# A change to a kernel

A Trainium2 kernel in raw Bass. Each change is traced through the code before it is run; then its result is given, and at the end why.

## The inputs

From the reference program:

~~~python
kernel_name = 'mk_adaln_ffn_d2_seqx_r4_9e93fd'
~~~

The reference program's inputs, by name, type and shape:

~~~text
x: float32 [32, 64, 1024]
cond_128: float32 [32, 128]
fside_S_0: float32 [64]
L0_cond_W0: float32 [128, 128]
L0_cond_b0: float32 [128]
L0_cond_W1: float32 [128, 128]
L0_cond_b1: float32 [128]
L0_cond_W2: float32 [128, 8]
L0_cond_b2: float32 [8]
L0_cond_weight: float32 [8, 64, 64, 1]
L0_cond_bias_k: float32 [8, 64]
L0_ffn_gate: float32 [8, 16]
L0_ffn_kernel: float32 [1024, 1024]
L0_ffn_bias: float32 [1024]
L0_ffn_lora_A: float32 [16, 32, 1024]
L0_ffn_lora_B: float32 [16, 1024, 32]
L0_ffn_lora_A_shared: float32 [32, 1024]
L0_ffn_lora_B_shared: float32 [1024, 32]
L1_cond_weight: float32 [64, 16, 9]
L1_cond_c_weight: float32 [64, 128]
L1_ffn_w12: float32 [2048, 1024]
L1_ffn_b12: float32 [2048]
L1_ffn_w3: float32 [1024, 1024]
L1_ffn_b3: float32 [1024]
~~~

## The kernel

This version passes the check below. Parts that the changes do not touch are left out, as marked.

~~~python
import numpy as np
import concourse.bass as bass
from concourse import mybir
from contextlib import ExitStack
F32 = mybir.dt.float32
F32R = mybir.dt.float32r
ALU = mybir.AluOpType
ACT = mybir.ActivationFunctionType
AX = mybir.AxisListType
P = 128
NB, NC, NL = 32, 64, 1024
ROWS = NB * NC
TILES = ROWS // P
KT = NL // P
HALF = 512
NE, ND = 8, 128
NG, ROWS_G = 8, ROWS // 8
TG = ROWS_G // P
NLORA, RANK = 16, 32
# ... lines 20 to 22 left out
PH, BLK = 8, NL // 8
CG, GRP, TAPS = 16, 4, 9
PAD = TAPS // 2
RB = ROWS // HALF
NJ = NL // P
def layered_kernel(nc, x, cond, fside, c0_w0, c0_b0, c0_w1, c0_b1, c0_w2, c0_b2, c0_weight, c0_bias_k,
                   f0_gate, f0_kernel, f0_bias, lora_a, lora_b, lora_a_s, lora_b_s,
                   c1_weight, c1_c_weight, w12, b12, w3, b3, out):
    ds = bass.ds
    x_rows = x.rearrange("b c l -> (b c) l")
    out_rows = out.rearrange("b c l -> (b c) l")
    x1_dram = nc.dram_tensor("x1_scratch", [ROWS, PH * (BLK + 1)], F32).ap()
# ... lines 35 to 40 stand in the diff
        BASE = -(-nc.sbuf_base // 64) * 64
        def at(name, shape, kb, dt=F32):
            return nc.alloc_sbuf_tensor_at(name, shape, dt, offset=BASE + int(kb * 1024))
        def sem(name):
            return ctx.enter_context(nc.semaphore(name))
        wk_hi = at("wk_hi", [P, KT, NL], 0, F32R)
        wk_lo = at("wk_lo", [P, KT, NL], 32, F32R)
        NA = (NG + 1) * RANK
        la_hi = at("la_hi", [P, KT, NA], 64, F32R)
        la_lo = at("la_lo", [P, KT, NA], 73, F32R)
        la_g = [at(f"la_g{s}", [P, KT, P], 82 + 4 * s, F32R) for s in range(2)]
# ... lines 52 to 55 left out
        HB = 4 * (BLK + 1)
        def blocks(tile):
            return tile[:, :, 0:HB].rearrange("p h (q b) -> p h q b", b=BLK + 1)[:, :, :, 0:BLK]
        def slots(tile):
            return tile[:, :, :].rearrange("p h e -> p (h e)")[:, 0:2 * HB]
# ... lines 61 to 71 left out
        b12_s = at("b12_s", [P, 2, NJ], 198.75)
        b1_j = at("b1_j", [P, 1], 198.875)
        gate_e = at("gate_e", [P, NG, R8], 199)
        raw = [at(f"raw{s}", [P, NL], k) for s, k in enumerate((199.75, 203.75, 90, 140))]
# ... lines 76 to 98 left out
        fside_s = tiny("fside_s", [NB, NC])
        yb_c, cb_c = tiny("yb_c", [NB, NC]), tiny("cb_c", [NB, NC])
        h1_s, h2_s = tiny("h1_s", [P, NB]), tiny("h2_s", [P, NB])
# ... lines 102 to 104 left out
        b0_s, b1_s, b2_s = tiny("b0_s", [P, 1]), tiny("b1_s", [P, 1]), tiny("b2_s", [NB, NE])
        lg, ex, att = tiny("lg", [NB, NE]), tiny("ex", [NB, NE]), tiny("att", [NB, NE, NPART])
        nmax, esum, rsum = tiny("nmax", [NB, 1]), tiny("esum", [NB, 1]), tiny("rsum", [NB, 1])
# ... lines 108 to 127 stand in the diff
        cond_in = sem("cond_in")
        mlp_in = sem("mlp_in")
        biask_in = sem("biask_in")
        small_in = sem("small_in")
        gate_in, la_in, las_in = sem("gate_in"), sem("la_in"), sem("las_in")
        expert_in, fbias_in, b12_in = sem("expert_in"), sem("fbias_in"), sem("b12_in")
        raw_in = [sem(f"raw_in{s}") for s in range(4)]
        raw_free = sem("raw_free")
        w_in = [sem(f"w_in{s}") for s in range(2)]
        w_free = sem("w_free")
# ... lines 138 to 177 left out
        conv_mm = sem("conv_mm")
        c_taken = sem("c_taken")
        c_hi_made = sem("c_hi_made")
        c_lo_made = sem("c_lo_made")
        turned = sem("turned")
        w_hi_made, w_lo_made = sem("w_hi_made"), sem("w_lo_made")
        g1_mm = sem("g1_mm")
        g2_mm = sem("g2_mm")
        b1_made = sem("b1_made")
        silu_made = sem("silu_made")
        h_made = sem("h_made")
# ... lines 189 to 200 stand in the diff
        POOL_WK = (0, 1, 2)
        def raw_of(k):
            return k if k < RAW_LBS else k + 1
# ... lines 204 to 208 left out
        lb_raw = [at(f"lb_raw{s}", [P, NL], 144.25 + 4 * s) for s in range(2)] + [raw[(RAW_LB + c) % 4] for c in range(2)]
        LB_FIRST, LB_NEXT = 96, 48
        W12_USES = 2 * NJ
# ... lines 212 to 221 left out
        def _(sp):
            def load_raw(n, src, rows=P):
                if n >= 4:
                    wait_slot(sp, n - 4)
                sp.dma_start(raw[n % 4][0:rows, :], src).then_inc(raw_in[n % 4], 16)
# ... lines 227 to 307 left out
            def rows_of_x1(i, first=False):
                for k in range(4):
# ... lines 310 to 314 left out
                    if not first:
# ... lines 316 to 318 left out
                        load_lb(0, group_lb(i * 2 + 2), 0)
                sp.wait_ge(u_mm, i * 4 + 8)
                load_lb(1, group_lb(i * 2 + 3), 0)
# ... lines 322 to 328 stand in the diff
                    dst = raw[s][32 * q:32 * q + 32, :].rearrange("b (m l) -> b m l", m=4)
                    sp.dma_start(dst, src(q)).then_inc(w_in[s], 16)
            def load_w12(j):
                for half in range(2):
                    if isinstance(j, int):
                        load_w(half, lambda q: w12_v[half, j, :, :, 256 * q:256 * q + 256])
                    else:
                        sp.wait_ge(w_free, j * 2 + half - 1)
                        load_w(half, lambda q: w12_v[half, ds(j, 1), :, :, 256 * q:256 * q + 256]
                               .rearrange("a b m l -> (a b) m l"))
            def load_w3(c):
                sp.wait_ge(w_free, W12_USES + c - 1)
                load_w(c % 2, lambda q: w3_v[c, :, :, 256 * q:256 * q + 256])
            def load_x8(t):
                s = t % 6
                if t >= 6:
                    sp.wait_ge(conv_mm, 2 * (t - 6) + 2)
# ... lines 346 to 352 left out
            def load_c_bias(half):
                rows = slice(half * ROWS // 2, (half + 1) * ROWS // 2)
                sp.dma_start(c_bias[:, rows], bias_dram[1, rows].partition_broadcast(P)).then_inc(c_bias_loaded[half], 16)
# ... lines 356 to 358 left out
            sp.wait_ge(y_mm, 2 * TILES)
            sp.wait_ge(xb_made, TILES)
# ... lines 361 to 364 left out
            store_x1(TILES - 2, 0, TILES + 1)
            store_x1(TILES - 1, 1, TILES + 2)
            load_c_bias(1)
            for s in range(2):
                sp.wait_ge(x1_stored[s], 144 * TILES // 2)
            for t in range(4, TILES):
                load_x8(t)
            def store_h(j, rb):
# ... lines 373 to 423 stand in the diff
            pool.wait_ge(consts_made, 1)
            pool.affine_select(out=ident[:, :], in_=ident[:, :], compare_op=ALU.not_equal, fill=1.0,
                               base=0, pattern=[[-1, P]], channel_multiplier=1).then_inc(consts_made, 1)
# ... lines 427 to 432 left out
            for dst, src in ((cw_raw[:, :], c1_c_weight), (w9_raw[:, :, :], c1_weight),
                             (fside_s[:, :], fside.partition_broadcast(NB))):
                pool.dma_start(dst, src).then_inc(small_in, 16)
# ... lines 436 to 442 left out
            for k in POOL_WK:
                pool.wait_ge(wk_hi_made, k + 1)
                pool.tensor_tensor(wk_lo[:, k, :], raw[k % 4][:, :], wk_hi[:, k, :], ALU.subtract).then_inc(wk_lo_pool, 1)
            pool.wait_ge(lbs_made, 1)
            pool.tensor_tensor(lbs_c[1][:, :].bitcast(F32R), lbs_t[:, :], lbs_c[0][:, :], ALU.subtract).then_inc(lbs_made, 1)
# ... lines 448 to 456 left out
            def x_plus_bias(slot, s):
                pool.tensor_tensor(blocks(x1_t[s]), x_in[slot][:, :].rearrange("p (b h q) -> p h q b", h=2, q=4), fb_v,
                                   ALU.add).then_inc(xb_made, 1)
            pool.wait_ge(fbias_in, 16)
            pool.wait_ge(lb_turned, 2)
            for s in range(2):
                pads = x1_t[s][:, :, :].rearrange("p h e -> p (h e)")
                pool.memset(pads[:, 0:HB].rearrange("p (q b) -> p q b", b=BLK + 1)[:, :, BLK:], 0.0).then_inc(pads_made, 1)
                pool.memset(pads[:, HB:2 * HB].rearrange("p (q b) -> p q b", b=BLK + 1)[:, :, 0:1], 0.0).then_inc(pads_made, 1)
# ... lines 466 to 468 left out
            with pool.Fori(0, 3) as i:
# ... lines 470 to 475 left out
                    pool.wait_ge(x_loaded[(k + 2) % 4], i * 16 + (16 if k < 2 else 32))
                    x_plus_bias((k + 2) % 4, k % 2)
            for t in range(TILES - 4, TILES - 2):
# ... lines 479 to 496 stand in the diff
            act.sem_inc(silu_made, 1)
            act.dma_start(w0_s[:, :], c0_w0).then_inc(cond_in, 16)
            with nc.allow_non_contiguous_dma(reason="a few columns of small arrays"):
                act.dma_start(b0_s[:, :], c0_b0.rearrange("(p a) -> p a", a=1)).then_inc(cond_in, 16)
                act.dma_start(b1_s[:, :], c0_b1.rearrange("(p a) -> p a", a=1)).then_inc(mlp_in, 16)
                act.dma_start(b2_s[:, :], c0_b2.partition_broadcast(NB)).then_inc(mlp_in, 16)
# ... lines 503 to 505 left out
            def la_hi_part(n):
                act.wait_ge(lora_mm, n + 1)
                act.activation(la_hi[:, 2 * n:2 * n + 2, 0:NG * RANK],
                               bank(LA_BANKS[n]).rearrange("p (a c) -> p a c", a=2), ACT.Copy).then_inc(la_hi_made, 1)
# ... lines 510 to 517 left out
            def wk_hi_part(k):
                n = raw_of(k)
                act.wait_ge(raw_in[n % 4], 16 * (n // 4 + 1))
                act.activation(wk_hi[:, k, :], raw[n % 4][:, :], ACT.Copy).then_inc(wk_hi_made, 1)
# ... lines 522 to 535 left out
            act.activation(mix[NC:, :, NC:].rearrange("p t (c o) -> p t c o", c=4), mix_result(1), ACT.Copy).then_inc(mix_made, 1)
# ... lines 537 to 539 left out
            act.activation(la_hi[:, :, NG * RANK:], bank(3)[:, 0:KT * RANK].rearrange("p (k r) -> p k r", r=RANK),
                           ACT.Copy).then_inc(las_hi_made, 1)
# ... lines 542 to 547 left out
            act.activation(lbs_c[0][:, :].bitcast(F32R), lbs_t[:, :], ACT.Copy).then_inc(lbs_made, 1)
# ... lines 549 to 553 left out
            for half in range(2):
                last = act.activation(taps[:, :, half, :].rearrange("p g (q o) -> p g q o", q=PH),
                                      bank(6 + half).rearrange("p (q g o) -> p g q o", q=PH, g=GRP), ACT.Copy)
            last.then_inc(taps_made, 1)
            wk_hi_part(6)
            act.wait_ge(lbs_stored, 32)
            lb_hi_part(0)
            lb_hi_part(1)
# ... lines 562 to 568 stand in the diff
                for k in range(2, 6):
                    split_y(i * 4 + k, (k // 2) % 2, k % 2)
            for k in range(2, 4):
                split_y(TILES - 4 + k, 1, k % 2)
            def w12_hi_part(j, s, first=False):
                for half in range(2):
                    act.wait_ge(turned, j * 2 + half + 1)
                    if half == 0 and not first:
                        act.wait_ge(g2_mm, j * 4)
                    act.activation(w12_hi[s][:, half, :, :].rearrange("p q m -> p (q m)"), w_t[half][:, :],
                                   ACT.Copy).then_inc(w_hi_made, 1)
            def c_hi_parts(i):
                for k in range(8):
                    act.wait_ge(c_taken, i * 8 + k + 9)
                    act.activation(c_hi[:, ds(i, 1), :, k * NC:(k + 1) * NC].rearrange("p a q (g o) -> p (a q) g o", g=GRP),
                                   c_f[k % 4][:, :].rearrange("p (g q o) -> p q g o", g=GRP, q=PH),
                                   ACT.Copy).then_inc(c_hi_made, 1)
            with act.Fori(0, 3) as i:
# ... lines 587 to 589 left out
            def silu(j, rb):
                if rb == 0:
                    act.wait_ge(silu_made, j * 4 + 1)
                    act.activation(b1_j[:, :], b12_s[:, 0, ds(j, 1)], ACT.Copy).then_inc(b1_made, 1)
                    act.wait_ge(b1_made, j + 1)
# ... lines 595 to 608 stand in the diff
                    silu(j, 0)
                    w12_hi_part(i * 2 + k + 1, 1 - k)
                    for rb in range(1, RB):
                        silu(j, rb)
            silu(6, 0)
            w12_hi_part(7, 1)
# ... lines 615 to 639 stand in the diff
            def link(ins):
                steps[0] += 1
                ins.then_inc(setup_chain, 1)
                dve.wait_ge(setup_chain, steps[0])
# ... lines 644 to 650 stand in the diff
                link(dve.tensor_tensor(m[:, :], src[:, 0:w], src[:, w:2 * w], ALU.add))
            dve.wait_ge(cond_t, 1)
            dve.tensor_copy(emb_t[:, :], bank(0)[:, 0:NB]).then_inc(emb_taken, 1)
# ... lines 654 to 658 left out
            def la_lo_part(n):
                dve.wait_ge(la_hi_made, n + 1)
                dve.tensor_tensor(la_lo[:, 2 * n:2 * n + 2, 0:NG * RANK], bank(LA_BANKS[n]).rearrange("p (a c) -> p a c", a=2),
                                  la_hi[:, 2 * n:2 * n + 2, 0:NG * RANK], ALU.subtract).then_inc(lora_taken, 1)
            def wk_lo_part(k):
                dve.wait_ge(wk_hi_made, k + 1)
                dve.tensor_tensor(wk_lo[:, k, :], raw[raw_of(k) % 4][:, :], wk_hi[:, k, :], ALU.subtract).then_inc(wk_lo_made, 1)
                dve.wait_ge(wk_lo_made, k + 1 - len(POOL_WK))
                dve.sem_inc(raw_free, 1)
# ... lines 668 to 711 left out
            def take_z(g, s, first=False):
# ... lines 713 to 718 left out
                for top in (0, 2 * RANK):
                    a, b = slice(top, top + RANK), slice(top + RANK, top + 2 * RANK)
                    dve.tensor_tensor(z_2[s][a, :], z[a, :], z_1[s][a, :], ALU.subtract)
                    last = dve.tensor_copy(z_2[s][b, :], z_1[s][a, :])
# ... lines 723 to 728 left out
            def turn_lora_b(c):
                dve.wait_ge(lb_in[c], 64)
                src = lb_raw[c][:, :].rearrange("p (n q k r) -> p k q n r", n=4, q=PH, k=OCT)
                for k in range(OCT):
                    last = dve.transpose(lb_t[:, k, c], src[:, k])
# ... lines 734 to 801 left out
            def turn(n_in, s, value, half, n_free):
                dve.wait_ge(w_in[s], value)
                if n_free is not None:
                    dve.wait_ge(w_lo_made, n_free)
                dve.transpose(w_t[half][:, :].rearrange("p (q m b) -> p q m b", q=PH, m=4),
                              raw[s][:, :].rearrange("p (m a q) -> p q m a", m=4, q=PH)).then_inc(turned, 1)
                dve.wait_ge(turned, n_in)
                dve.sem_inc(w_free, 1)
            def turn_w12(j, first=False):
                for half in range(2):
                    turn(j * 2 + half + 1, half, j * 64 + 64, half, None if first else j * 2 + half - 1)
            def w12_lo_part(j, s):
                for half in range(2):
                    dve.wait_ge(w_hi_made, j * 2 + half + 1)
# ... lines 816 to 827 stand in the diff
                                  c_f[k % 4][:, :].rearrange("p (g q o) -> p q g o", g=GRP, q=PH),
                                  c_hi[:, ds(i, 1), :, k * NC:(k + 1) * NC].rearrange("p a q (g o) -> p (a q) g o", g=GRP),
                                  ALU.subtract).then_inc(c_lo_made, 1)
            def take_c(i):
                for k in range(8):
                    b = i * 8 + k
                    dve.wait_ge(conv_mm, b + 1)
                    dve.wait_ge(c_lo_made, b + 1)
                    dve.tensor_tensor(c_f[k % 4][:, :].rearrange("p (g q o) -> p g q o", g=GRP, q=PH),
                                      bank(k).rearrange("p (g q o) -> p g q o", g=GRP, q=PH),
                                      c_bias[:, ds(b * NC, NC)].rearrange("p (g o) -> p g o", g=GRP)
                                      .unsqueeze(2).to_broadcast([P, GRP, PH, CG]), ALU.add).then_inc(c_taken, 1)
# ... lines 840 to 842 left out
            dve.wait_ge(xb_made, TILES)
            dve.wait_ge(u_mm, TILES + 4)
# ... lines 845 to 852 left out
            for s in range(2):
                dve.wait_ge(x1_stored[s], 144 * TILES // 2)
            def hidden(j, rb):
                dve.wait_ge(g2_mm, j * 4 + rb + 5)
                dve.wait_ge(silu_made, j * 4 + rb + 2)
                if not (isinstance(j, int) and j == 0):
# ... lines 859 to 926 stand in the diff
                for n, (l, r) in enumerate(((l_hi, r_hi), (l_hi, r_lo), (l_lo, r_hi))):
                    for dst, src in zip(o, r):
                        ins = mm(dst, l, src, first and n == 0, last and n == 2)
                return ins
            def la_result(n):
                dst = bank(LA_BANKS[n])
                for a in range(2):
                    cols = dst[:, a * ROWS_G:(a + 1) * ROWS_G].rearrange("p (g k r) -> p k g r", k=OCT, r=R8)
                    for k in range(OCT):
                        c0 = (2 * n + a) * P
                        last = mm(cols[:, k], la_raw[:, k, c0:c0 + P], gate_e[:, :, :].rearrange("p g r -> p (g r)"),
                                  True, True)
                last.then_inc(lora_mm, 1)
            pe.wait_ge(consts_made, 2)
            pe.wait_ge(cond_in, 48)
            pe.transpose(bank(0)[:, 0:NB], emb_s[:, :], ident[0:NB, 0:NB]).then_inc(cond_t, 1)
# ... lines 943 to 951 left out
            mm(bank(0)[0:NB, 128:136], h2_s[:, :], w2_s[:, :], True, True).then_inc(lg_mm, 1)
# ... lines 953 to 964 left out
            for q in range(4):
                pe.wait_ge(part_taken, q + 1)
                for o in range(OC):
                    last = pe.transpose(bank(4 + q)[:, o * P:(o + 1) * P],
                                        mix_t[:, OC * q + o, :, :].rearrange("p d i -> p (d i)"), ident[:, :])
                last.then_inc(mix_mm, 1)
            def small_turns():
# ... lines 972 to 975 left out
                for k in range(KT):
                    last = pe.transpose(bank(3)[:, k * RANK:(k + 1) * RANK], las_raw[:, k * P:(k + 1) * P],
# ... lines 978 to 982 left out
            def turn_taps():
                pe.wait_ge(wpad_made, 1)
                pe.wait_ge(lora_taken, 4)
                for half in range(2):
                    for q in range(PH):
                        k0 = 8 + 8 * half - q
                        last = pe.transpose(bank(6 + half)[:, q * NC:(q + 1) * NC],
                                            wpad[:, k0:k0 + PH, :].rearrange("o k c -> o (k c)"), ident[0:NC, 0:NC])
                last.then_inc(taps_mm, 1)
            def lb_result_mm(n):
# ... lines 993 to 997 left out
                dst = bank(LB_BANKS[n])
                for odd in range(2):
                    src = lb_t[:, 2 * (n % 2) + odd, 2 * (n // 2):2 * (n // 2) + 2].rearrange("p c q b -> p (c q b)")
                    last = mm(dst[64 * odd:64 * odd + 64, :], gate_e[:, :, :].rearrange("p g r -> p (g r)"), src,
                              True, True)
                last.then_inc(lora_mm, 1)
            def y_tile(t, slot, loaded, first=False):
                pe.wait_ge(x_loaded[slot], loaded)
                for h in range(2):
                    if not first:
                        pe.wait_ge(y_taken, t * 2 + h - 1)
                    for k in range(4):
                        c0 = (4 * h + k) * P
                        last = mm(bank(h)[:, k * P:(k + 1) * P], x_in[slot][:, c0:c0 + P],
                                  mix[:, ds(t, 1), :].rearrange("p a r -> p (a r)"), True, True)
                    last.then_inc(y_mm, 1)
            def z_group(g, s, first=False):
# ... lines 1015 to 1018 left out
                dst = bank(6)[:, 0:ROWS_G]
                for k in range(KT):
                    mm(dst, la_g[s][:, k, :], y_hi[s][:, :, k, :], k == 0, False)
                    last = mm(dst, la_g[s][:, k, :], y_lo[s][:, :, k, :], False, k == KT - 1)
                last.then_inc(z_mm, 1)
            def u_step(k, s, a):
                dst = [bank(2 + 2 * a), bank(3 + 2 * a)]
# ... lines 1026 to 1029 left out
            def u_tile(t, s, a, lb_value):
                pe.wait_ge(y_lo_made, t * 2 + 2)
                pe.wait_ge(x1_made, t + 1)
                for k in range(KT):
                    dst = u_step(k, s, a)
# ... lines 1035 to 1037 left out
            def u_lora(dst, t, s, a, g):
                pe.wait_ge(z_taken, g + 1)
                rows = slice(a * P, (a + 1) * P)
                for z, b in ((z_1, lb_1), (z_2, lb_2)):
                    for half in range(2):
                        last = mm(dst[half], z[s][:, rows], b[s][:, half * HALF:(half + 1) * HALF], False, b is lb_2)
# ... lines 1044 to 1071 left out
            for k in range(3, 5):
                dst, dst1 = first_u(0, k), first_u(1, k)
            turn_taps()
            for k in range(5, 7):
                dst, dst1 = first_u(0, k), first_u(1, k)
# ... lines 1077 to 1080 left out
            dst, dst1 = first_u(0, 7), first_u(1, 7)
# ... lines 1082 to 1110 left out
            def convolve(b):
# ... lines 1112 to 1116 left out
                pe.wait_ge(c_taken, b + 1)
                for g in range(GRP):
                    src, dst = x8[t % 6][:, (b % 2) * GRP + g, :], bank(b % 8)[:, g * P:(g + 1) * P]
                    mm(dst, src[:, 0:BLK], taps[:, g, 0, :], True, False)
                    last = mm(dst, src[:, 1:BLK + 1], taps[:, g, 1, :], False, True)
                last.then_inc(conv_mm, 1)
            pe.wait_ge(y_taken, 2 * TILES)
            for b in range(NB):
                convolve(b)
            def gate_step(j, s, first=False):
                pe.wait_ge(w_lo_made, j * 2 + 2)
                for rb in range(RB):
                    if first:
                        pe.wait_ge(c_lo_made, 8 * (rb + 1) + 4)
                        pe.wait_ge(c_taken, NB - 8 + 2 * (rb + 1) + 8)
                    pe.wait_ge(h_made, j * 4 + rb + 1)
                    for half, done in ((0, g1_mm), (1, g2_mm)):
                        for q in range(PH):
                            last = products([bank(2 * rb + half)], w12_hi[s][:, half, q, :], w12_lo[s][:, half, q, :],
                                            [c_hi[:, rb, q, :]], [c_lo[:, rb, q, :]], q == 0, q == PH - 1)
                        last.then_inc(done, 1)
            gate_step(0, 0, True)
            gate_step(1, 1)
# ... lines 1140 to 1161 stand in the diff
        'L1_ffn_w12', 'L1_ffn_b12', 'L1_ffn_w3', 'L1_ffn_b3']
def kernel(**inputs):
    import concourse.bacc as bacc
# ... lines 1165 to 1167 left out
    for name in _INS:
        a = np.ascontiguousarray(inputs[name])
        arrays[f"in_{name}"] = a
        args.append(nc.dram_tensor(f"in_{name}", a.shape, mybir.dt.from_np(a.dtype), kind="ExternalInput").ap())
# ... lines 1172 to 1175 left out
~~~

## The check

Each version is built for the chip and then run in the instruction-level simulator with its race detector on. The run must end, and the outputs must be finite and agree with the reference within bounds. A version can fail by a data race, a semaphore race, a deadlock, NaN or inf, wrong values, a read of memory that it has not written, or a refusal by the build. The simulator fills memory that was never written with NaN and refuses most reads of bytes that still belong to an earlier tile.

## Change 1, to the kernel above

~~~diff
--- before.py
+++ after.py
@@ -35,6 +35,7 @@
     x8_dram = nc.dram_tensor("x8_scratch", [PH, CG, NB * GRP, BLK + 1], F32).ap()
     h_dram = nc.dram_tensor("h_scratch", [NJ, P, ROWS], F32).ap()
     lb_dram = nc.dram_tensor("lora_b_scratch", [NG + 1, 2, RANK, NL], F32).ap()
+    r_dram = nc.dram_tensor("r_scratch", [ROWS, NL], F32).ap()
     bias_dram = nc.dram_tensor("bias_scratch", [2, ROWS], F32).ap()
     ctx = ExitStack()
     with ctx:
@@ -108,20 +109,36 @@
         c_hi = at("c_hi", [P, RB, PH, HALF], 0, F32R)
         c_lo = at("c_lo", [P, RB, PH, HALF], 64, F32R)
         x8 = [at(f"x8_{s}", [P, 2 * GRP, BLK + 1], 128 + 4.03125 * s) for s in range(6)]
-        c_f = [at(f"c_f{s}", [P, HALF], k) for s, k in enumerate((160.25, 162.25, 164.25, 194.25))]
+        c_f = [at(f"c_f{s}", [P, HALF], k) for s, k in enumerate((160.25, 162.25, 164.25, 194.5))]
         w_t = [at(f"w_t{s}", [P, NL], 152.25 + 4 * s) for s in range(2)]
         w12_hi = [at("w12_hi0", [P, 2, PH, P], 166.25, F32R), at("w12_hi1", [P, 2, PH, P], 128, F32R)]
         w12_lo = [at("w12_lo0", [P, 2, PH, P], 174.25, F32R), at("w12_lo1", [P, 2, PH, P], 136, F32R)]
         silu_s = [at(f"silu_s{s}", [P, HALF], 144.25 + 2 * s) for s in range(2)]
         h_s = [at(f"h_s{s}", [P, HALF], k) for s, k in enumerate((148.25, 150.25, 160.25, 162.25))]
-        w3_hi = [at("w3_hi0", [P, NJ, HALF], 166.25, F32R), at("w3_hi1", [P, NJ, HALF], 32, F32R)]
-        w3_lo = [at("w3_lo0", [P, NJ, HALF], 182.25, F32R), at("w3_lo1", [P, NJ, HALF], 96, F32R)]
-        h_in = [at(f"h_in{s}", [P, NJ, P], 4 * s) for s in range(2)]
-        h_hi = [at(f"h_hi{s}", [P, NJ, P], 8 + 4 * s, F32R) for s in range(2)]
-        h_lo = [at(f"h_lo{s}", [P, NJ, P], 64 + 4 * s, F32R) for s in range(2)]
-        x1_in = [at(f"x1_in{s}", [P, 2, HB + 1], 72 + 4.0625 * s) for s in range(2)]
-        res = [at(f"res{s}", [P, NL], 16 + 4 * s) for s in range(2)]
-        b3_s = at("b3_s", [P, NL], 24)
+        x1_in = at("x1_in", [P, 2, HB + 1], 182.25)
+        r_t = at("r_t", [P, NL], 186.3125)
+        b3_s = at("b3_s", [P, NL], 190.3125)
+        QH = KT // 2
+        UNITS = TILES // 2
+        w3_n1 = at("w3_n1", [P, NJ, HALF], 182.25)
+        w3_n2 = at("w3_n2", [P, NJ, HALF], 166.25)
+        def w3_slot(name, lo_kb, hi_kb, whole=None):
+            return (at(f"{name}_f", [P, QH, HALF], lo_kb)[:, :, :] if whole is None else whole,
+                    at(f"{name}_hi", [P, QH, HALF], hi_kb, F32R), at(f"{name}_lo", [P, QH, HALF], lo_kb, F32R))
+        B11 = w3_slot("w3_b11", 182.25, 64, w3_n1[:, 0:QH, :])
+        B21 = w3_slot("w3_b21", 190.25, 72, w3_n1[:, QH:, :])
+        B12 = w3_n2[:, 0:QH, :]
+        B22 = w3_slot("w3_b22", 174.25, 96, w3_n2[:, QH:, :])
+        T1, T2 = w3_slot("w3_t1", 0, 80), w3_slot("w3_t2", 8, 88)
+        T3, T4 = w3_slot("w3_t3", 16, 32), w3_slot("w3_t4", 24, 40)
+        h_f = [at(f"h_f{s}", [P, NJ, 2, P], (166.25, 112)[s]) for s in range(2)]
+        h_lo = [at(f"h_lo{s}", [P, NJ, 2, P], (166.25, 112)[s], F32R) for s in range(2)]
+        hs_f = [at(f"hs_f{s}", [P, 4, QH, P], (104, 120)[s]) for s in range(2)]
+        hs_lo = [at(f"hs_lo{s}", [P, 4, QH, P], (104, 120)[s], F32R) for s in range(2)]
+        h_hi0 = [at(f"h_hi0{s}", [P, NJ, P], (199.75, 136)[s], F32R) for s in range(2)]
+        h_hi1 = [at(f"h_hi1{s}", [P, QH, P], (203.75, 140)[s], F32R) for s in range(2)]
+        hs_hi = [at(f"hs_hi{s}", [P, 4, QH, P], (152.25, 128)[s], F32R) for s in range(2)]
+        res = [at(f"res{s}", [P, 2, NL], 48 + 8 * s) for s in range(2)]
         ps = ctx.enter_context(nc.psum_tensor("ps", [P, 8 * HALF], F32))
         def bank(n, k=1):
             return ps[:, n * HALF:(n + k) * HALF]
@@ -189,12 +206,15 @@
         h_stored = [sem(f"h_stored{s}") for s in range(RB)]
         b3_in = sem("b3_in")
         h_loaded = [sem(f"h_loaded{s}") for s in range(2)]
-        x1_loaded = [sem(f"x1_loaded{s}") for s in range(2)]
+        x1_loaded, r_made, r_stored = sem("x1_loaded"), sem("r_made"), sem("r_stored")
+        w3_hi_made, w3_lo_made, w3_sum_made = sem("w3_hi_made"), sem("w3_lo_made"), sem("w3_sum_made")
+        hs_made = sem("hs_made")
         h_hi_made, h_lo_made = sem("h_hi_made"), sem("h_lo_made")
-        res_made = sem("res_made")
+        res_loaded = [sem(f"res_loaded{s}") for s in range(2)]
         o_mm = sem("o_mm")
         out_made = sem("out_made")
         out_stored = [sem(f"out_stored{s}") for s in range(2)]
+        OUT_BANK = {"x": 0, "y": 2, "w": 4}
         N_LORA = 8
         LA_BANKS, LB_BANKS = (4, 5, 6, 7), (7, 6, 7, 6)
         RAW_LBS, RAW_LB = 4, KT + 1
@@ -322,7 +342,7 @@
             rows_of_x1(0, True)
             with sp.Fori(1, 3) as i:
                 rows_of_x1(i)
-            w12_v = w12.rearrange("(h m b j) l -> h j b m l", h=2, m=4, b=32, j=NJ)
+            w12_v = w12.rearrange("(h m j b) l -> h j b m l", h=2, m=4, j=NJ, b=32)
             w3_v = w3.rearrange("(c m b) l -> c b m l", c=NJ, m=4, b=32)
             def load_w(s, src):
                 for q in range(4):
@@ -373,51 +393,79 @@
                 sp.wait_ge(h_made, j * 4 + rb + 5)
                 sp.dma_start(h_dram[ds(j, 1), :, rb * HALF:(rb + 1) * HALF].rearrange("a p r -> (a p) r"),
                              h_s[rb][:, :]).then_inc(h_stored[rb], 16)
-            with sp.Fori(0, NJ - 1) as j:
+            def load_x1(t):
+                sp.wait_ge(r_made, t + 1)
+                sp.dma_start(slots(x1_in), x1_dram[ds(t * P, P), :]).then_inc(x1_loaded, 16)
+            def store_r(t):
+                sp.wait_ge(r_made, t + 2)
+                sp.dma_start(r_dram[ds(t * P, P), :], r_t[:, :]).then_inc(r_stored, 16)
+            sp.wait_ge(conv_mm, NB)
+            sp.dma_start(b3_s[:, :], b3.partition_broadcast(P)).then_inc(b3_in, 16)
+            sp.wait_ge(c_taken, NB + 8)
+            with sp.Fori(0, 4) as j:
+                load_w12(j + 1)
+                for rb in range(RB):
+                    load_x1(j * 4 + rb)
+                    store_h(j, rb)
+                    store_r(j * 4 + rb)
+            with sp.Fori(4, NJ - 2) as j:
                 load_w12(j + 1)
                 for rb in range(RB):
                     store_h(j, rb)
-            def load_h(t, s):
-                sp.dma_start(h_in[s][:, :, :], h_dram[:, :, ds(t * P, P)].rearrange("j p r -> p j r")).then_inc(h_loaded[s], 16)
-            def load_x1(t, s):
-                sp.dma_start(slots(x1_in[s]), x1_dram[ds(t * P, P), :]).then_inc(x1_loaded[s], 16)
+            load_w12(NJ - 1)
+            store_h(NJ - 2, 0)
             load_w3(0)
             load_w3(1)
-            store_h(NJ - 1, 0)
+            store_h(NJ - 2, 1)
             load_w3(2)
             load_w3(3)
-            sp.wait_ge(g2_mm, 4 * NJ + 1)
+            store_h(NJ - 2, 2)
+            store_h(NJ - 2, 3)
+            for c in range(4, 8):
+                load_w3(c)
+            def load_h(u, s):
+                sp.dma_start(h_f[s][:, :, :, :].rearrange("p j t r -> p j (t r)"),
+                             h_dram[:, :, ds(u * 2 * P, 2 * P)].rearrange("j p r -> p j r")).then_inc(h_loaded[s], 16)
+            def load_res(u, s):
+                for a in range(2):
+                    sp.dma_start(res[s][:, a, :], r_dram[ds(u * 2 * P + a * P, P), :]).then_inc(res_loaded[s], 16)
+            store_h(NJ - 1, 0)
+            store_h(NJ - 1, 1)
             sp.wait_ge(h_stored[0], 16 * NJ)
+            sp.wait_ge(w3_sum_made, 4)
             load_h(0, 0)
-            load_x1(0, 0)
+            store_h(NJ - 1, 2)
+            sp.wait_ge(r_stored, 16 * TILES)
+            sp.wait_ge(g2_mm, 4 * NJ + 4)
+            load_res(0, 0)
+            store_h(NJ - 1, 3)
             load_h(1, 1)
-            store_h(NJ - 1, 1)
-            load_w3(4)
-            load_w3(5)
-            sp.wait_ge(g2_mm, 4 * NJ + 2)
-            load_x1(1, 1)
-            sp.dma_start(b3_s[:, :], b3.partition_broadcast(P)).then_inc(b3_in, 16)
-            store_h(NJ - 1, 2)
-            load_w3(6)
-            load_w3(7)
-            store_h(NJ - 1, 3)
+            load_res(1, 1)
             for rb in range(1, RB):
                 sp.wait_ge(h_stored[rb], 16 * NJ)
-            def store_out(t, s, made, cols=slice(0, NL)):
+            def store_block(u, s, a, half, made):
                 sp.wait_ge(out_made, made)
-                sp.dma_start(out_rows[ds(t * P, P), cols], res[s][:, cols]).then_inc(out_stored[s], 16)
-            with sp.Fori(1, TILES // 2) as i:
+                cols = slice(half * HALF, (half + 1) * HALF)
+                sp.dma_start(out_rows[ds(u * 2 * P + a * P, P), cols], res[s][:, a, cols]).then_inc(out_stored[s], 16)
+            def store_tile(u, s, a, made):
+                sp.wait_ge(out_made, made)
+                sp.dma_start(out_rows[ds(u * 2 * P + a * P, P), :], res[s][:, a, :]).then_inc(out_stored[s], 16)
+            def rows_of_out(u, s, last=False):
+                store_tile(u, s, 0, u * 7 + 6)
+                store_tile(u, s, 1, u * 7 + 7)
+                if not last:
+                    sp.wait_ge(o_mm, u * 7 + 7)
+                    load_h(u + 2, s)
+                    sp.wait_ge(out_stored[s], (u - s) * 16 + 32)
+                    load_res(u + 2, s)
+            with sp.Fori(0, UNITS // 2 - 1) as i:
                 for s in range(2):
-                    sp.wait_ge(h_lo_made, i * 2 + s - 1)
-                    load_h(i * 2 + s, s)
-                    sp.wait_ge(res_made, i * 2 + s - 1)
-                    load_x1(i * 2 + s, s)
-                    store_out(i * 2 + s - 2, s, i * 4 + 2 * s + 2)
-            store_out(TILES - 2, 0, 2 * TILES + 2)
-            for half in range(2):
-                store_out(TILES - 1, 1, 2 * TILES + 3 + half, slice(half * HALF, (half + 1) * HALF))
-            sp.wait_ge(out_stored[0], 16 * TILES // 2)
-            sp.wait_ge(out_stored[1], 16 * TILES // 2 + 16)
+                    rows_of_out(i * 2 + s, s)
+            rows_of_out(UNITS - 2, 0, True)
+            for a, half, n in ((0, 0, 2), (1, 1, 5), (0, 1, 6), (1, 0, 7)):
+                store_block(UNITS - 1, 1, a, half, 7 * (UNITS - 1) + n)
+            sp.wait_ge(out_stored[0], 16 * UNITS)
+            sp.wait_ge(out_stored[1], 16 * (UNITS + 2))
         @block.gpsimd
         def _(pool):
             pool.memset(ident[:, :], 0.0).then_inc(consts_made, 1)
@@ -479,18 +527,6 @@
                 pool.wait_ge(x1_stored[t % 2], 144 * (t // 2 + 1))
                 pool.wait_ge(x_loaded[(t + 2) % 4], 16 * ((t + 2) // 4 + 1))
                 x_plus_bias((t + 2) % 4, t % 2)
-            pool.wait_ge(b3_in, 16)
-            def residual(s, loaded, free):
-                pool.wait_ge(x1_loaded[s], loaded)
-                if free is not None:
-                    pool.wait_ge(out_stored[s], free)
-                pool.tensor_tensor(res[s][:, :].rearrange("p (b h q) -> p h q b", h=2, q=4), blocks(x1_in[s]),
-                                   b3_s[:, :].rearrange("p (b h q) -> p h q b", h=2, q=4), ALU.add).then_inc(res_made, 1)
-            for s in range(2):
-                residual(s, 16, None)
-            with pool.Fori(0, TILES // 2 - 1) as i:
-                for s in range(2):
-                    residual(s, i * 16 + 32, i * 16 + 16)
         @block.scalar
         def _(act):
             act.sem_inc(c_taken, 8)
@@ -562,7 +598,10 @@
             wk_hi_part(7)
             with nc.allow_non_contiguous_dma(reason="a few columns of small arrays"):
                 act.dma_start(f_bias[:, :], f0_bias.partition_broadcast(P)).then_inc(fbias_in, 16)
-                act.dma_start(b12_s[:, :, :], b12.rearrange("(h p j) -> p h j", h=2, j=NJ)).then_inc(b12_in, 16)
+                for m in range(4):
+                    for h in range(2):
+                        act.dma_start(b12_s[32 * m:32 * m + 32, h, :],
+                                      b12.rearrange("(h m j b) -> h m b j", h=2, m=4, j=NJ)[h, m]).then_inc(b12_in, 16)
             lb_hi_part(2)
             lb_hi_part(3)
             with act.Fori(0, 3) as i:
@@ -595,14 +634,11 @@
                 act.wait_ge(g1_mm, j * 4 + rb + 1)
                 act.wait_ge(h_made, j * 4 + rb + 3)
                 act.activation(silu_s[rb % 2][:, :], bank(2 * rb), ACT.Silu, bias=b1_j[:, :]).then_inc(silu_made, 1)
-            def w3_hi_part(c):
-                half, col = c // 4, (c % 4) * P
-                act.wait_ge(turned, W12_USES + c + 1)
-                act.activation(w3_hi[half][:, :, col:col + P], w_t[c % 2][:, :].rearrange("p (j n) -> p j n", j=NJ),
-                               ACT.Copy).then_inc(w_hi_made, 1)
+            def w3_hi_part(operand):
+                act.activation(operand[1][:, :, :], operand[0], ACT.Copy).then_inc(w3_hi_made, 1)
             act.wait_ge(c_lo_made, NB + 4)
             act.wait_ge(conv_mm, NB)
-            act.wait_ge(b12_in, 16)
+            act.wait_ge(b12_in, 16 * 8)
             with act.Fori(0, 3) as i:
                 for k in range(2):
                     j = i * 2 + k
@@ -615,25 +651,39 @@
             for rb in range(1, RB):
                 silu(6, rb)
             silu(7, 0)
-            w3_hi_part(0)
-            w3_hi_part(1)
+            act.wait_ge(g2_mm, 4 * NJ + 1)
+            w3_hi_part(B11)
+            w3_hi_part(B21)
             silu(7, 1)
-            w3_hi_part(2)
-            w3_hi_part(3)
-            def h_hi_part(t, s, loaded):
+            act.wait_ge(g2_mm, 4 * NJ + 2)
+            act.wait_ge(w3_sum_made, 2)
+            w3_hi_part(T1)
+            w3_hi_part(T2)
+            def h_hi_part(u, s, loaded):
                 act.wait_ge(h_loaded[s], loaded)
-                act.wait_ge(o_mm, t * 2 + 2)
-                act.activation(h_hi[s][:, :, :], h_in[s][:, :, :], ACT.Copy).then_inc(h_hi_made, 1)
+                act.activation(h_hi0[s][:, :, :], h_f[s][:, :, 0, :], ACT.Copy).then_inc(h_hi_made, 1)
+                act.activation(h_hi1[s][:, :, :], h_f[s][:, QH:, 1, :], ACT.Copy).then_inc(h_hi_made, 1)
+            def hs_hi_part(u, s):
+                act.wait_ge(hs_made, u * 4 + 4)
+                for n in range(2):
+                    act.activation(hs_hi[s][:, 2 * n:2 * n + 2, :, :], hs_f[s][:, 2 * n:2 * n + 2, :, :], ACT.Copy).then_inc(h_hi_made, 1)
+            act.wait_ge(turned, W12_USES + 8)
+            silu(7, 2)
             h_hi_part(0, 0, 16)
-            silu(7, 2)
+            act.wait_ge(g2_mm, 4 * NJ + 3)
+            w3_hi_part(B22)
+            act.wait_ge(w3_sum_made, 4)
+            w3_hi_part(T3)
+            w3_hi_part(T4)
+            hs_hi_part(0, 0)
+            silu(7, 3)
+            act.wait_ge(g2_mm, 4 * NJ + 4)
             h_hi_part(1, 1, 16)
-            act.wait_ge(g2_mm, 4 * NJ + 3)
-            for c in range(4, 8):
-                w3_hi_part(c)
-            silu(7, 3)
-            with act.Fori(1, TILES // 2) as i:
+            hs_hi_part(1, 1)
+            with act.Fori(1, UNITS // 2) as i:
                 for s in range(2):
                     h_hi_part(i * 2 + s, s, i * 16 + 16)
+                    hs_hi_part(i * 2 + s, s)
         @block.vector
         def _(dve):
             steps = [0]
@@ -644,7 +694,7 @@
             dve.sem_inc(x1_made, 2)
             dve.sem_inc(c_lo_made, 4)
             dve.sem_inc(h_made, 4)
-            dve.sem_inc(out_made, 4)
+            dve.sem_inc(r_made, 1)
             dve.wait_ge(consts_made, 2)
             for n, m in enumerate(m_r):
                 src, w = (m_r[n - 1] if n else ident), m.shape[1]
@@ -816,12 +866,19 @@
                     dve.tensor_tensor(w12_lo[s][:, half, :, :].rearrange("p q m -> p (q m)"), w_t[half][:, :],
                                       w12_hi[s][:, half, :, :].rearrange("p q m -> p (q m)"), ALU.subtract).then_inc(w_lo_made, 1)
             def turn_w3(c):
-                turn(W12_USES + c + 1, c % 2, 64 * (NJ + c // 2 + 1), c % 2, W12_USES + c - 1)
-            def w3_lo_part(c):
-                half, col = c // 4, (c % 4) * P
-                dve.wait_ge(w_hi_made, W12_USES + c + 1)
-                dve.tensor_tensor(w3_lo[half][:, :, col:col + P], w_t[c % 2][:, :].rearrange("p (j n) -> p j n", j=NJ),
-                                  w3_hi[half][:, :, col:col + P], ALU.subtract).then_inc(w_lo_made, 1)
+                dst = (w3_n1, w3_n2)[c // 4]
+                dve.wait_ge(w_in[c % 2], 64 * (NJ + c // 2 + 1))
+                dve.transpose(dst[:, :, (c % 4) * P:(c % 4 + 1) * P].rearrange("p q (m b) -> p q m b", m=4),
+                              raw[c % 2][:, :].rearrange("p (m q a) -> p q m a", m=4, q=NJ)).then_inc(turned, 1)
+                dve.wait_ge(turned, W12_USES + c + 1)
+                dve.sem_inc(w_free, 1)
+            def w3_sum(dst, a, b, n):
+                dve.tensor_tensor(dst[0], a, b, ALU.subtract).then_inc(w3_sum_made, 1)
+                dve.wait_ge(w3_sum_made, n)
+            def w3_lo_part(operand, n):
+                dve.wait_ge(w3_hi_made, n)
+                dve.tensor_tensor(operand[2][:, :, :], operand[0], operand[1][:, :, :],
+                                  ALU.subtract).then_inc(w3_lo_made, 1)
             def c_lo_part(i, k):
                 dve.wait_ge(c_hi_made, i * 8 + k + 1)
                 dve.tensor_tensor(c_lo[:, ds(i, 1), :, k * NC:(k + 1) * NC].rearrange("p a q (g o) -> p (a q) g o", g=GRP),
@@ -859,68 +916,133 @@
                     dve.wait_ge(h_stored[rb], j * 16)
                 dve.scalar_tensor_tensor(out=h_s[rb][:, :], in0=bank(2 * rb + 1), scalar=b12_s[:, 1, ds(j, 1)],
                                          in1=silu_s[rb % 2][:, :], op0=ALU.add, op1=ALU.mult).then_inc(h_made, 1)
-            dve.wait_ge(b12_in, 16)
+            dve.wait_ge(b12_in, 16 * 8)
             dve.wait_ge(c_lo_made, NB + 4)
-            def gate_steps(i):
+            def residual(j, rb):
+                dve.wait_ge(x1_loaded, (j * 4 + rb) * 16 + 16)
+                if not (isinstance(j, int) and j == 0 and rb == 0):
+                    dve.wait_ge(r_stored, (j * 4 + rb) * 16)
+                dve.tensor_tensor(r_t[:, :].rearrange("p (b h q) -> p h q b", h=2, q=4), blocks(x1_in),
+                                  b3_s[:, :].rearrange("p (b h q) -> p h q b", h=2, q=4), ALU.add).then_inc(r_made, 1)
+            def gate_steps(i, with_residual):
                 for k in range(2):
                     j = i * 2 + k
                     hidden(j, 0)
                     turn_w12(j + 1)
+                    if with_residual:
+                        residual(j, 0)
                     hidden(j, 1)
                     w12_lo_part(j + 1, 1 - k)
-                    hidden(j, 2)
-                    hidden(j, 3)
-            gate_steps(0)
-            with dve.Fori(1, 3) as i:
-                gate_steps(i)
+                    if with_residual:
+                        residual(j, 1)
+                    for rb in range(2, RB):
+                        hidden(j, rb)
+                        if with_residual:
+                            residual(j, rb)
+            dve.wait_ge(b3_in, 16)
+            gate_steps(0, True)
+            gate_steps(1, True)
+            gate_steps(2, False)
+            dve.wait_ge(r_stored, 16 * TILES)
             hidden(6, 0)
             turn_w12(7)
             hidden(6, 1)
             w12_lo_part(7, 1)
-            hidden(6, 2)
-            hidden(6, 3)
-            def h_lo_part(t, s):
-                dve.wait_ge(h_hi_made, t + 1)
-                dve.tensor_tensor(h_lo[s][:, :, :], h_in[s][:, :, :], h_hi[s][:, :, :], ALU.subtract).then_inc(h_lo_made, 1)
-            def take_out(t, s):
-                dve.wait_ge(res_made, t + 1)
-                for half in range(2):
-                    dve.wait_ge(o_mm, t * 2 + half + 5)
-                    cols = slice(half * HALF, (half + 1) * HALF)
-                    dve.tensor_tensor(res[s][:, cols], bank(2 * s + half), res[s][:, cols], ALU.add).then_inc(out_made, 1)
-            hidden(7, 0)
             turn_w3(0)
             turn_w3(1)
-            w3_lo_part(0)
-            w3_lo_part(1)
-            hidden(7, 1)
+            hidden(6, 2)
             turn_w3(2)
             turn_w3(3)
-            w3_lo_part(2)
-            w3_lo_part(3)
-            turn_w3(4)
-            turn_w3(5)
-            h_lo_part(0, 0)
+            hidden(6, 3)
+            for c in range(4, 8):
+                turn_w3(c)
+            def h_sums(u, s):
+                a11, a12 = h_f[s][:, 0:QH, 0, :], h_f[s][:, QH:, 0, :]
+                a21, a22 = h_f[s][:, 0:QH, 1, :], h_f[s][:, QH:, 1, :]
+                s1, s2, s3, s4 = [hs_f[s][:, n] for n in range(4)]
+                dve.tensor_tensor(s1, a21, a22, ALU.add).then_inc(hs_made, 1)
+                dve.tensor_tensor(s3, a11, a21, ALU.subtract).then_inc(hs_made, 1)
+                dve.wait_ge(hs_made, u * 4 + 1)
+                dve.tensor_tensor(s2, s1, a11, ALU.subtract).then_inc(hs_made, 1)
+                dve.wait_ge(hs_made, u * 4 + 3)
+                dve.tensor_tensor(s4, a12, s2, ALU.subtract).then_inc(hs_made, 1)
+            def h_lo_tile0(u, s):
+                dve.wait_ge(hs_made, u * 4 + 4)
+                dve.wait_ge(h_hi_made, u * 4 + 1)
+                dve.tensor_tensor(h_lo[s][:, :, 0, :], h_f[s][:, :, 0, :], h_hi0[s][:, :, :], ALU.subtract).then_inc(h_lo_made, 1)
+            def h_lo_tile1(u, s):
+                dve.wait_ge(h_hi_made, u * 4 + 2)
+                dve.tensor_tensor(h_lo[s][:, QH:, 1, :], h_f[s][:, QH:, 1, :], h_hi1[s][:, :, :], ALU.subtract).then_inc(h_lo_made, 1)
+            def h_lo_sums(u, s, n):
+                dve.wait_ge(h_hi_made, u * 4 + 3 + n)
+                part = slice(2 * n, 2 * n + 2)
+                dve.tensor_tensor(hs_lo[s][:, part, :, :], hs_f[s][:, part, :, :], hs_hi[s][:, part, :, :],
+                                  ALU.subtract).then_inc(h_lo_made, 1)
+            ADDS = (("x", 0, 0), ("w", 0, 0), ("x", 0, 1), ("y", 1, 1), ("x", 1, 1), ("y", 0, 1), ("x", 1, 0))
+            PARTIAL = {1: 0, 4: 3, 5: 2}
+            def add(u, s, n, loaded=None):
+                b, a, half = ADDS[n]
+                if n == 0:
+                    dve.wait_ge(res_loaded[s], loaded)
+                if n in PARTIAL:
+                    dve.wait_ge(out_made, u * 7 + PARTIAL[n] + 1)
+                dve.wait_ge(o_mm, u * 7 + n + 1)
+                cols = res[s][:, a, half * HALF:(half + 1) * HALF]
+                dve.tensor_tensor(cols, bank(OUT_BANK[b] + s), cols, ALU.add).then_inc(out_made, 1)
+            hidden(7, 0)
+            dve.wait_ge(g2_mm, 4 * NJ + 1)
+            w3_sum(T1, B12, B11[0], 1)
+            w3_sum(T2, B22[0], T1[0], 2)
+            w3_lo_part(B11, 1)
+            hidden(7, 1)
+            dve.wait_ge(g2_mm, 4 * NJ + 2)
+            w3_sum(T3, B22[0], B12, 3)
+            w3_sum(T4, B21[0], T2[0], 4)
+            w3_lo_part(B21, 2)
+            w3_lo_part(T1, 3)
+            w3_lo_part(T2, 4)
             hidden(7, 2)
-            h_lo_part(1, 1)
-            w3_lo_part(4)
-            w3_lo_part(5)
-            turn_w3(6)
-            turn_w3(7)
-            w3_lo_part(6)
-            w3_lo_part(7)
+            dve.wait_ge(g2_mm, 4 * NJ + 3)
+            dve.wait_ge(h_loaded[0], 16)
+            h_sums(0, 0)
+            h_lo_tile0(0, 0)
+            h_lo_tile1(0, 0)
+            w3_lo_part(B22, 5)
+            w3_lo_part(T3, 6)
+            h_lo_sums(0, 0, 0)
+            h_lo_sums(0, 0, 1)
             hidden(7, 3)
-            with dve.Fori(1, TILES // 2) as i:
-                for s in range(2):
-                    take_out(i * 2 + s - 2, s)
-                    h_lo_part(i * 2 + s, s)
-            for s in range(2):
-                take_out(TILES - 2 + s, s)
+            w3_lo_part(T4, 7)
+            add(0, 0, 0, 32)
+            add(0, 0, 1)
+            def rest_of_unit(u, s, loaded):
+                dve.wait_ge(h_loaded[1 - s], loaded)
+                h_sums(u + 1, 1 - s)
+                add(u, s, 2)
+                h_lo_tile0(u + 1, 1 - s)
+                add(u, s, 3)
+                h_lo_tile1(u + 1, 1 - s)
+                add(u, s, 4)
+                h_lo_sums(u + 1, 1 - s, 0)
+                add(u, s, 5)
+                h_lo_sums(u + 1, 1 - s, 1)
+                add(u, s, 6)
+            rest_of_unit(0, 0, 16)
+            def out_unit(u, s, loaded):
+                add(u, s, 0, u_loaded(u, s))
+                add(u, s, 1)
+                rest_of_unit(u, s, loaded)
+            def u_loaded(u, s):
+                return (u - s) * 16 + 32
+            with dve.Fori(0, UNITS // 2 - 1) as i:
+                out_unit(i * 2 + 1, 1, i * 16 + 32)
+                out_unit(i * 2 + 2, 0, i * 16 + 32)
+            for n in range(7):
+                add(UNITS - 1, 1, n, 16 * UNITS)
         @block.tensor
         def _(pe):
             pe.sem_inc(u_mm, 4)
             pe.sem_inc(g2_mm, 4)
-            pe.sem_inc(o_mm, 4)
             def mm(o, l, r, start, stop):
                 return pe.matmul(o, l, r, start=start, stop=stop)
             def products(o, l_hi, l_lo, r_hi, r_lo, first, last):
@@ -1140,22 +1262,49 @@
             with pe.Fori(1, NJ // 2) as i:
                 for k in range(2):
                     gate_step(i * 2 + k, k)
-            def out_tile(t, s, first=False):
-                pe.wait_ge(h_lo_made, t + 1)
-                pe.wait_ge(out_made, t * 2 + 2)
-                for half in range(2):
+            def out_product(o, left, right, first):
+                for k in range(QH):
+                    (l_hi, l_lo), (r_hi, r_lo) = left(k), (right[1][:, k, :], right[2][:, k, :])
+                    for n, (l, r) in enumerate(((l_hi, r_hi), (l_hi, r_lo), (l_lo, r_hi))):
+                        last = pe.matmul(o, l, r, start=first and k == 0 and n == 0, stop=k == QH - 1 and n == 2,
+                                         skip_group_check=True)
+                last.then_inc(o_mm, 1)
+            def out_unit(u, s, first=False, early=False):
+                x, y, w = [bank(OUT_BANK[b] + s) for b in "xyw"]
+                a11 = lambda k: (h_hi0[s][:, k, :], h_lo[s][:, k, 0, :])
+                a12 = lambda k: (h_hi0[s][:, QH + k, :], h_lo[s][:, QH + k, 0, :])
+                a22 = lambda k: (h_hi1[s][:, k, :], h_lo[s][:, QH + k, 1, :])
+                s1, s2, s3, s4 = [lambda k, n=n: (hs_hi[s][:, n, k, :], hs_lo[s][:, n, k, :]) for n in range(4)]
+                def w3_ready(n):
                     if first:
-                        pe.wait_ge(w_lo_made, W12_USES + 4 * (half + 1))
-                    for j in range(NJ):
-                        last = products([bank(2 * s + half)], h_hi[s][:, j, :], h_lo[s][:, j, :],
-                                        [w3_hi[half][:, j, :]], [w3_lo[half][:, j, :]], j == 0, j == NJ - 1)
-                    last.then_inc(o_mm, 1)
-            pe.wait_ge(h_made, 4 + 4 * (NJ - 1) + 2)
-            out_tile(0, 0, True)
-            out_tile(1, 1)
-            with pe.Fori(1, TILES // 2) as i:
+                        pe.wait_ge(w3_lo_made, n)
+                pe.wait_ge(h_lo_made, u * 4 + 1)
+                w3_ready(1)
+                if not early:
+                    pe.wait_ge(out_made, (u - 1) * 7)
+                out_product(x, a11, B11, True)
+                w3_ready(2)
+                out_product(w, a12, B21, True)
+                pe.wait_ge(h_lo_made, u * 4 + 3)
+                w3_ready(4)
+                pe.wait_ge(out_made, u * 7 + 1)
+                out_product(x, s2, T2, False)
+                out_product(y, s1, T1, True)
+                pe.wait_ge(h_lo_made, u * 4 + 4)
+                w3_ready(6)
+                pe.wait_ge(out_made, u * 7 + 3)
+                out_product(x, s3, T3, False)
+                pe.wait_ge(out_made, u * 7 + 4)
+                out_product(y, s4, B22, False)
+                w3_ready(7)
+                pe.wait_ge(out_made, u * 7 + 5)
+                out_product(x, a22, T4, False)
+            pe.wait_ge(h_made, 4 + 4 * NJ)
+            out_unit(0, 0, True, True)
+            out_unit(1, 1, False, True)
+            with pe.Fori(1, UNITS // 2) as i:
                 for s in range(2):
-                    out_tile(i * 2 + s, s)
+                    out_unit(i * 2 + s, s)
 _INS = ['x', 'cond_128', 'fside_S_0', 'L0_cond_W0', 'L0_cond_b0', 'L0_cond_W1', 'L0_cond_b1', 'L0_cond_W2', 'L0_cond_b2',
         'L0_cond_weight', 'L0_cond_bias_k', 'L0_ffn_gate', 'L0_ffn_kernel', 'L0_ffn_bias', 'L0_ffn_lora_A',
         'L0_ffn_lora_B', 'L0_ffn_lora_A_shared', 'L0_ffn_lora_B_shared', 'L1_cond_weight', 'L1_cond_c_weight',
~~~

### Trace

1. Hunks in order.
- Scratch: `r_dram` is added.
- SBUF map: `c_f[3]` moves to 194.5. `x1_in`, `r_t` and `b3_s` go to 182.25-194.3125. New `w3_n1`, `w3_n2`, B/T operands, `h_f`, `hs_f`, their hi/lo parts, and `res` with two tiles.
- Semaphores: `r_made`, `r_stored`, `w3_hi_made`, `w3_lo_made`, `w3_sum_made`, `hs_made`, `res_loaded`. `OUT_BANK` gives banks 0-5.
- SP: w12 row order; residual traffic inside the gate loop; peeled `load_w12(NJ - 1)`; new tail loads and stores.
- Pool: residual removed.
- ACT: b12 in eight DMAs; `w3_hi_part` on whole operands; the wait on `turned` moves.
- DVE: direct turning of w3, sums, residual, seven adds per unit.
- PE: seven products per two-tile unit.

2. Row order. Tile j, partition 32m+b now holds hidden unit 256m+32j+b. b12 is loaded as `(h m j b) -> h m b j`, which gives the same unit. In `load_w`, w3 columns 256q.. go to partitions 32q.., and `"p (m q a) -> p q m a"` puts unit 256q+32j+a in partition 32q+a of tile j. All three agree, and eight b12 DMAs give 128, the value both engines wait for.

3. Algebra. T1=B12-B11, T2=B22-T1, T3=B22-B12, T4=B21-T2; S1=A21+A22, S2=S1-A11, S3=A11-A21, S4=A12-S2. C11=A11B11+A12B21. x becomes A11B11+S2T2 and is added to C12; y=S1T1 goes to C22; x+S3T3 goes to C22; y+S4B22 goes to C12; x+A22T4 goes to C21. This is the Winograd scheme with the sign of T4 folded in.

4. PSUM. Does PE write x while DVE reads it? The second x product waits `out_made` u*7+1, the third u*7+3, the fourth u*7+5; y's second waits u*7+4. Each value covers the matching add in `ADDS`. Reuse of a bank pair at unit u waits (u-1)*7, so unit u-2 is fully read. Unit 0 starts after `h_made` 36, when all gate banks are drained. `start` clears only x, y or w, each alone in its bank, and DVE reads do not alter the written bits (the Trainium skill, PSUM page), so resumed accumulation adds.

5. Residual loop. t=0: `r_made` starts at 1, so `load_x1(0)` passes; DVE waits `x1_loaded` 16 and raises `r_made` to 2; `store_r(0)` waits 2. t=7: load waits 8, DVE waits 128 loaded and `r_stored` 112. t=15: last store gives 256, and DVE waits 256 before overwriting `r_t` through `w3_n1`. `x1_in` ends at 182.25+4136 B = 186.289 KiB, below `r_t` at 186.3125. The earlier owners of this region are partly in omitted lines; the printed waits are on `conv_mm` 32 and `c_taken` 40.

6. Peeled load. `load_w12(NJ - 1)` has an int argument and so skips the `w_free` wait. Can it overwrite `raw` before `turn_w12(6)` has read it? SP passed `store_h(5, 3)` first, which waits `h_made` 28, made by `hidden(5, 3)`, which DVE issues after `turn_w12(6)` and its wait on `turned`. Ordered.

7. w3 loads. `load_w3(0)` waits `w_free` 15 and `load_w3(2)` waits 17. `turn_w3(0)` precedes `hidden(6, 2)` on DVE, and SP needs only `hidden(6, 1)` before `load_w3(2)`. There is no cycle. `turn_w3(4)` writes over `w12_hi0/lo0` after `hidden(6, 3)`, which waited `g2_mm` 32, so step 6 is finished.

8. Who orders ACT's first reads of `w3_n1`? B11[0] is `w3_n1[:, 0:QH, :]`, all 512 columns. Turns 0, 1, 2 and 3 write 128 columns each, so all four must finish before `w3_hi_part(B11)`. ACT runs `silu(7, 0)`, then `act.wait_ge(g2_mm, 4 * NJ + 1)`, then `w3_hi_part(B11)` and `w3_hi_part(B21)`.
- `silu(7, 0)` waits `h_made` 7*4+0+3 = 31. The count starts at 4, and `hidden(j, rb)` brings it to 4j+rb+5, so 31 is `hidden(6, 2)`.
- DVE order is `turn_w3(0)`, `turn_w3(1)`, `hidden(6, 2)`, `turn_w3(2)`, `turn_w3(3)`, `hidden(6, 3)`. Value 31 covers turns 0 and 1 only.
- `g2_mm` 33 is the first block of gate step 7. PE waits there on `w_lo_made` 16 and `h_made` 7*4+0+1 = 29, both from before any w3 turn. `g2_mm` 32 and below need nothing later.
- `g1_mm` 29 comes through the same PE step.
- The old `w3_hi_part` waited `turned` W12_USES+c+1. The new one has no such wait; `act.wait_ge(turned, W12_USES + 8)` comes after B11, B21, T1 and T2.
Thus nothing orders ACT's read of columns 256-511 of B11 and B21 after DVE's writes in turns 2 and 3.

9. Could another engine's wait close step 8? `w3_sum_made` 2 is waited only before T1, after both reads. DVE's own sums wait on `g2_mm` 33, the wrong direction for ACT. In time, the block of 48 matmuls probably finishes after turns 2 and 3, so the values may come out right; but turns 2 and 3 depend on DMA arrival, which PE does not wait for. The ordering is timing only.

10. Rest of w3. hi order is B11, B21, T1, T2, B22, T3, T4, matching DVE's values 1-7 and PE's 1, 2, 4, 6, 7. Each lo part overwrites its float source after the last sum that reads it: B11 after sum 1, B21 and T2 after sum 4, B22 after sum 3. T1/T2 floats at 0-16 follow 33, T3/T4 floats at 16-32 follow 34, B22/T3/T4 hi follow 35.

11. h and output. `load_h(0, 0)` over B12 waits `w3_sum_made` 4. `h_f1`, `res` and `hs_f1` follow `g2_mm` 36. `load_h(u + 2)` waits `o_mm` u*7+7. ACT's write to `h_hi0[0]` over `raw[0]` waits `turned` 24. Unit 7 waits `res_loaded[1]` 128, four units of 32. Stores sum to 128 and to 96+64 = 160, the awaited values. Units 1 to 6 run in the loop, and unit 6 prepares unit 7. No cycle appears in the tail: `load_h(0, 0)` needs sums 1-4 and `hidden(7, 1)`, both ahead of DVE's wait on it.

12. Weighing. The algebra, counts and PSUM order hold. The one fault is step 8: an ACT read and two DVE writes of the same SBUF bytes with no ordering path. The race detector should report this even where timing gives right numbers. The forecast is a data race at `w3_hi_part(B11)`.

Verdict before the run: it fails with a data race (chance of passing: 22 in 100).

### Result

The version failed with a data race.

~~~text
RaceCondition: Single-core race (core 0)
READ(w3_n1_160) without proper synchronization with prior op WRITE(w3_n1_160) which is DVE instruction #315, but this READ is only synchronized with DVE instructions through #314.
Prior Instruction I-2601 : DVE StreamTranspose wait:S[w_in0]>=640 out=[dt.float32@w3_n1_160_set+256:[[4096, 128], [512, 8], [1, 128]]] in=[dt.float32@raw0_84_set:[[1024, 128], [32, 8], [256, 4], [1, 32]]]  update:S[turned]++1
Current Instruction I-1674 : ACT Activation wait:S[g2_mm]>=33 out=[dt.float32r@w3_b11_hi_162_set:[[2048, 128], [1, 2048]]] in=[dt.float32@w3_n1_160_set:[[4096, 128], [1, 2048]], 0, 1, 0] func=ActivationFunctionType.Copy  update:S[w3_hi_made]++1
~~~

## Trying a fix

Step 8 found it. DVE #315, waiting w_in0 at 640 and writing at offset 256, is `turn_w3(2)`; the ACT read at g2_mm 33 is `w3_hi_part(B11)`, synchronized only through #314. ACT needs `turned` at `W12_USES + 4`, covering all four `w3_n1` writes before both reads.

~~~diff
--- before.py
+++ after.py
@@ -653,4 +653,5 @@
             silu(7, 0)
             act.wait_ge(g2_mm, 4 * NJ + 1)
+            act.wait_ge(turned, W12_USES + 4)
             w3_hi_part(B11)
             w3_hi_part(B21)
~~~

The count 20 is reached only after turns 0 to 3, so the reads of B11 and B21 follow every write of `w3_n1`. No cycle appears: those turns precede `hidden(6, 3)` and need nothing that ACT issues after `silu(7, 0)`. Later increments of `turned` follow the counted ones through DVE's own waits. The remaining risk is a later hidden fault in the new output stage, whose printed counts and space hold. Chance of passing: 85 in 100.

The patched version passed the check.

The run confirms that the added wait closes the reported race and builds no deadlock; the patched version was not run on a chip. The patch cures the fault and keeps all of the new scheme. It gives up only ACT's freedom to start B11 before turn 3 is complete. The printed code shows no other place to mend: T1 and T2 wait on `w3_sum_made`, and B22 follows the wait for `W12_USES + 8`.

## Why change 1 failed

The deciding rule is in the Trainium skill's overview: engines run independently unless a semaphore joins them, and unsynchronised access to the same memory is a real hazard. Before the change each `w3_hi_part(c)` carried `act.wait_ge(turned, W12_USES + c + 1)`, so ACT read a chunk only after its own turn. On a chip a late w3 DMA would let ACT read stale columns; not run.

The trace in hindsight. Step 8 decided it, and it holds: the wait that ACT passes in `silu(7, 0)` covers turns 0 and 1 only.

Step 9's "probably finishes after turns 2 and 3" was a guess about timing, and no run tested it. Step 5 left the earlier owners of the 182.25 region to omitted lines. The patched version, differing by one wait, settles for the simulator the doubts about that region, the peeled `load_w12(NJ - 1)`, the bank reuse and the tail counts.

To carry over. When a per-chunk conversion is replaced by one over a whole operand, check that the reader on another engine still waits for the last chunk's writer, and trace each remaining wait back to the producer instruction it actually covers.
